# A change to a kernel

A Trainium2 kernel in Tile for eight cores. Each change is traced through the code before it is run; then its result is given, and at the end why.

## The inputs

From the reference program:

~~~python
kernel_name = 'mk_seq_preln_d1_jaxref_r4_b820ba'
~~~

The reference program's inputs, by name, type and shape, before any split over the cores:

~~~text
L0_attn_x: bfloat16 [4, 1024, 256]
L0_attn_wq: bfloat16 [256, 256]
L0_attn_bq: bfloat16 [256]
L0_attn_wk: bfloat16 [256, 256]
L0_attn_bk: bfloat16 [256]
L0_attn_wv: bfloat16 [256, 256]
L0_attn_bv: bfloat16 [256]
L0_attn_wo: bfloat16 [256, 256]
L0_attn_bo: bfloat16 [256]
L0_ffn_wqkv: bfloat16 [2, 256, 1536]
L0_ffn_q_scale: bfloat16 [2, 64]
L0_ffn_k_scale: bfloat16 [2, 64]
L0_ffn_wo: bfloat16 [2, 512, 256]
L0_ffn_ln_g: bfloat16 [2, 256]
L0_ffn_ln_b: bfloat16 [2, 256]
L0_ffn_w1: bfloat16 [2, 256, 1364]
L0_ffn_b1: bfloat16 [2, 1364]
L0_ffn_w2: bfloat16 [2, 682, 256]
L0_ffn_b2: bfloat16 [2, 256]
~~~

## The kernel

This version passes the check below. Parts that the changes do not touch are left out, as marked.

~~~python
import numpy as np
import ml_dtypes
import concourse.bass as bass
import concourse.tile as tile
from concourse import mybir
from concourse.libnrt import (
    PhysicalAddress,
    get_dma_mask_from_physical,
    logical_to_physical_core_id,
)
F32 = mybir.dt.float32
BF = mybir.dt.bfloat16
AF = mybir.ActivationFunctionType
OP = mybir.AluOpType
POOL = mybir.EngineType.Pool
GROUPS = [list(range(8))]
HID = 682
C0 = 32
NT = C0 + 640
LN2 = float(np.log(2.0))
def input_shard_spec():
    hb = "hbm"
    return {
        "L0_attn_x": (("core_a", "core_b"), None, None),
        "L0_attn_wq": (None, hb),
        "L0_attn_wk": (None, hb),
        "L0_attn_wv": (None, hb),
        "L0_attn_bq": (hb,),
        "L0_attn_bk": (hb,),
        "L0_attn_bv": (hb,),
    }
def _bf(a):
    return np.ascontiguousarray(a.astype(np.float32)).astype(ml_dtypes.bfloat16)
def _consts():
    p = np.arange(128)
    ident = np.eye(128)
    ones = np.full((128, 128), 1.0 / 256.0)
    blk = (p[:, None] // 32 == np.arange(4)[None, :]).astype(np.float64)
    one_col = np.ones((128, 128))
    key, qry = p[:, None], p[None, :]
    mask = np.concatenate([np.where(key >= qry, 0.0, -1e9), np.where(key <= qry, 0.0, -1e9)], axis=1)
    cap = np.where(key <= qry, 3e38, 0.0)
    fixed = np.concatenate([ident, ones, blk, one_col, mask, cap], axis=1)
    half = np.arange(0, 64, 2, dtype=np.float64)
    inv_freq = 1.0 / 10000.0 ** (half / 64.0)
    t = np.arange(-128, 512, dtype=np.float64)
    ang = inv_freq[:, None] * t[None, :]
    base = (half + 0.4 * 64) / (1.4 * 64)
# ... lines 49 to 52 left out
    tab = np.tile(tab, (4, 1, 1))
# ... lines 54 to 58 left out
def _peer(arm, rank):
    base = arm.logical - arm.logical % 8
    phys = logical_to_physical_core_id(base + rank, arm.node_id_4, trn_type="TRN2")
    pa = PhysicalAddress.from_phys(phys)
    return pa, get_dma_mask_from_physical(arm.pa.phys, phys)
# ... lines 64 to 77 left out
def _program(tc, ins, outs, consts, pid, par, gp, safe):
    nc = tc.nc
    V, A, P, T, S = nc.vector, nc.scalar, nc.gpsimd, nc.tensor, nc.sync
# ... lines 81 to 84 left out
    cp = es.enter_context(tc.sbuf_pool(name="const", bufs=1))
    wk2 = es.enter_context(tc.sbuf_pool(name="work", bufs=2))
    wk5 = es.enter_context(tc.sbuf_pool(name="work5", bufs=5))
    wk4 = es.enter_context(tc.sbuf_pool(name="work4", bufs=4))
    psS = es.enter_context(tc.psum_pool(name="psS", bufs=2))
    ps3 = es.enter_context(tc.psum_pool(name="ps3", bufs=3))
    psA = es.enter_context(tc.psum_pool(name="psA", bufs=1))
    def pS():
        return psS.tile([128, 2, 512], F32, name="pS")
    def pm(shape=None, dt=F32):
        return ps3.tile(shape or [128, 512], dt, name="pm", tag="m")
    pq = pm
    A.preload_act_table_set("natural_log_exp_and_others")
    inv = None if safe else gp.tile([128, 128], F32, name="inv")
    xt = cp.tile([128, 8, 256], BF, name="xt")
    xv = x[0].rearrange("(w p) d -> p w d", p=128)
    fix = cp.tile([128, 772], BF, name="fix")
    ident, ones, blk, onec = fix[:, 0:128], fix[:, 128:256], fix[:, 256:260], fix[:, 260:388]
    maskt = fix[:, 388:644]
    causal = fix[:, 644:772]
    wa = cp.tile([128, 3, 2, 128], BF, name="wa")
    for j in range(4):
        S.dma_start(out=xt[:, 2 * j : 2 * j + 2, :], in_=xv[:, 2 * j : 2 * j + 2, :])
    A.dma_start(out=fix[:], in_=d_fix[:, :])
    for i, n in enumerate(("wq", "wk", "wv")):
        A.dma_start(out=wa[:, i], in_=ins["L0_attn_" + n][:, :].rearrange("(c p) d -> p c d", p=128))
    vrow = cp.tile([1, 5120], BF, name="vrow", tag="vg")
    voff = {}
    cur = 0
    for n in ("attn_bq", "attn_bk", "attn_bo", "ffn_q_scale", "ffn_k_scale", "ffn_ln_g", "ffn_ln_b", "ffn_b2", "ffn_b1"):
        ap = ins["L0_" + n]
        size = int(np.prod(ap.shape))
        src = ap[:] if len(ap.shape) == 1 else ap[:, :].flatten()
        (P if n in ("attn_bq", "attn_bk") else S).dma_start(out=vrow[0:1, cur : cur + size], in_=src.unsqueeze(0))
        voff[n] = cur
        cur += size
    bvb = cp.tile([128, 128], BF, name="bvb")
    P.dma_start(out=bvb[:], in_=ins["L0_attn_bv"][:].unsqueeze(0).to_broadcast([128, 128]))
    hsel = cp.tile([128, 8], F32, name="hsel")
    P.dma_start(out=hsel[:], in_=d_hsel[:, :])
    hm = cp.tile([128, 1], F32, name="hm")
    S.dma_start(out=hm[:], in_=d_hm[bass.ds(pid, 1), :, :].rearrange("o p f -> (o p) f"))
    xo = cp.tile([128, 5, 256], BF, name="xo")
    S.dma_start(out=xo[:, 0, :], in_=x[0, bass.ds(par * 384, 128), :])
# ... lines 129 to 131 left out
    xrow = cp.tile([1, 256], BF, name="xrow")
    S.dma_start(out=xrow[:], in_=x[0, bass.ds(par * 383, 1), :])
    woa = cp.tile([128, 2, 256], BF, name="woa")
    S.dma_start(out=woa[:], in_=ins["L0_attn_wo"][:, :].rearrange("(c p) d -> p c d", p=128))
    wv = cp.tile([128, 2, 2, 512], BF, name="wv")
    wtmp = [cp.tile([128, 2, 1024], BF, name=f"wtmp{l}", tag="wtmp") for l in range(2)]
    wo = cp.tile([128, 2, 4, 256], BF, name="wo")
    w1 = cp.tile([128, 2, 2, 1364], BF, name="w1")
    w2 = cp.tile([128, 2, 6, 256], BF, name="w2")
    tab = cp.tile([128, 4, 640], BF, name="tab")
    S.dma_start(out=tab[:], in_=d_tab[:, :, :])
    for l in range(2):
# ... lines 144 to 146 left out
        S.dma_start(out=wv[:, l], in_=wsrc[:, :, 1024:1536])
        S.dma_start(out=w1[:, l], in_=ins["L0_ffn_w1"][l].rearrange("(c p) d -> p c d", p=128))
        S.dma_start(out=wo[:, l], in_=ins["L0_ffn_wo"][l].rearrange("(c p) d -> p c d", p=128))
        S.dma_start(
            out=w2[:, l, 0:5], in_=ins["L0_ffn_w2"][l, 0:640, :].rearrange("(c p) d -> p c d", p=128)
        )
        S.dma_start(out=w2[0:42, l, 5], in_=ins["L0_ffn_w2"][l, 640:682, :])
    def col(dst, off, width=128, start=True, stop=True):
        T.matmul(dst, lhsT=vrow[0:1, off : off + width], rhs=onec[0:1, 0:1], start=start, stop=stop)
    ca = cp.tile([128, 4], F32, name="ca")
    pc = pm([128, 4])
    col(pc[:, 0:1], voff["attn_bq"])
    col(pc[:, 1:2], voff["attn_bk"])
    col(pc[:, 2:3], voff["attn_bo"])
    col(pc[:, 3:4], voff["attn_bo"] + 128)
    V.tensor_scalar(out=ca[:, 0:1], in0=pc[:, 0:1], scalar1=0.25, scalar2=None, op0=OP.mult)
    V.tensor_copy(out=ca[:, 1:4], in_=pc[:, 1:4])
    eps = cp.tile([128, 1], F32, name="eps")
    V.memset(eps[:], 1e-5)
    rb = cp.tile([128, 1], F32, name="rb")
    V.memset(rb[:], 8.0 * LN2)
    va = cp.tile([128, 8, 8, 17], BF, name="va")
    P.memset(va[:], 1.0)
    zt = cp.tile([128, 2, 1024], BF, name="zt")
    kT = cp.tile([128, 1024], BF, name="kT")
    qv = cp.tile([128, 8, 1024], BF, name="qv", tag="qv")
    def prologue(b):
        for j in (2 * b, 2 * b + 1):
            mv = wk2.tile([128, 2, 2], F32, name="mv")
            for i in range(2):
                st = wk2.tile([128, 6], F32, name="st")
                V.bn_stats(out=st[:], in_=xt[:, 2 * j + i, :])
                V.bn_aggr(out=mv[:, i, :], in_=st[:])
            rs = wk2.tile([128, 2], F32, name="rs")
            A.activation(out=rs[:], in_=mv[:, :, 1], func=AF.Ln, bias=eps[:])
            A.activation(out=rs[:], in_=rs[:], func=AF.Exp, scale=-0.5)
            zp = pm([128, 2, 256], BF)
            for i in range(2):
                z = wk2.tile([128, 256], BF, name="z")
                V.tensor_scalar(
                    out=z[:], in0=xt[:, 2 * j + i, :], scalar1=mv[:, i, 0:1], scalar2=rs[:, i : i + 1],
                    op0=OP.subtract, op1=OP.mult,
                )
                for c in range(2):
                    T.transpose(
                        out=zp[:, c, i * 128 : i * 128 + 128], in_=z[:, c * 128 : c * 128 + 128], identity=ident
                    )
            A.copy(out=zt[:, :, j * 256 : j * 256 + 256], in_=zp[:])
        sl = slice(b * 512, b * 512 + 512)
        pk = pq()
        for c in range(2):
            T.matmul(pk[:], lhsT=wa[:, 1, c, :], rhs=zt[:, c, sl], start=c == 0, stop=c == 1)
        A.activation(out=kT[:, sl], in_=pk[:], func=AF.Identity, bias=ca[:, 1:2])
        pqq = pq()
        for c in range(2):
            T.matmul(pqq[:], lhsT=wa[:, 0, c, :], rhs=zt[:, c, sl], start=c == 0, stop=c == 1)
        qt = wk2.tile([128, 512], BF, name="qt")
        A.activation(out=qt[:], in_=pqq[:], func=AF.Identity, bias=ca[:, 0:1], scale=0.25)
        for v in range(8):
            V.tensor_scalar(
                out=qv[:, v, b * 512 + 256 : b * 512 + 512], in0=qt[:, 256:512], scalar1=hsel[:, v : v + 1],
                scalar2=None, op0=OP.mult,
            )
        for v in range(8):
# ... lines 211 to 227 left out
    ot_own = cp.tile([128, 1024], BF, name="ot_own")
    acc = {}
    def stir(ap, n, rhs=None):
        for _ in range(n):
            T.matmul(ap, lhsT=ident, rhs=fix[:, 0 : ap.shape[-1]] if rhs is None else rhs, start=True, stop=True, skip_group_check=True)
    def warm(n):
        t = pS()
        for i in range(n):
            stir(t[:, i % 2, :], 1)
    def max_a(qi):
        mx = wk2.tile([128, 8], F32, name="mx")
# ... lines 239 to 252 left out
    def scores_a(qi, kb):
# ... lines 254 to 268 left out
        pe = wk4.tile([128, 8, 128], BF, name="pe", tag="pex")
        A.activation(out=pe[:], in_=s[:].rearrange("p j (v q) -> p (j v) q", v=4), func=AF.Exp)
# ... lines 271 to 273 left out
    def values_a(pe, qi, kb):
        if qi not in acc:
            acc[qi] = (psA.tile([128, 8, 17], F32, name="pa"), [0])
        po, count = acc[qi]
# ... lines 278 to 286 left out
    def finish_a(qi, po):
        rc = wk2.tile([128, 8], F32, name="rc")[:] if safe else inv[:, 8 * qi : 8 * qi + 8]
        V.reciprocal(out=rc, in_=po[:, :, 16])
        on = wk2.tile([128, 8, 16], BF, name="on")
        V.tensor_tensor(
            out=on[:], in0=po[:, :, 0:16], in1=rc.unsqueeze(2).to_broadcast([128, 8, 16]), op=OP.mult
        )
        op_ = pq([128, 128], BF)
        T.transpose(out=op_[:], in_=on[:].rearrange("p h d -> p (h d)"), identity=ident)
        V.tensor_copy(out=ot_own[:, qi * 128 : qi * 128 + 128], in_=op_[:])
    ot_own = cp.tile([128, 1024], BF, name="ot_own")
    pending = []
    blocks = [(qi, kb) for qi in (3, 2, 0, 4, 1, 5, 6, 7) for kb in [qi] + list(range(qi))]
    def attend_a(n, flush=False):
        for _ in range(n):
            qi, kb = blocks.pop(0)
            pending.append((scores_a(qi, kb), qi, kb))
            if len(pending) > 2:
                values_a(*pending.pop(0))
        while flush and pending:
            values_a(*pending.pop(0))
    ot = cp.tile([128, 2, NT], BF, name="ot")
    P.memset(ot[:, :, 0 : C0 + 128], 0.0)
    def exchange_a(w):
# ... lines 311 to 314 left out
        with tc.collective(replica_groups=GROUPS, shared_outs=shared, sems=1, alternate_barrier_sems=True) as cc:
            (sem,) = cc.sems
            for arm in tc.SwitchCoreId([POOL]):
                r = arm.logical % 8
                h = r % 2
                def parts(dst):
                    g = w - 1 + 4 * (dst % 2)
                    out_ = [(here, slice(128 * g, 128 * g + 128))]
                    if w == 1 and dst % 2:
                        out_.append((slice(0, C0 + 128), slice(384 - C0, 512)))
                    return out_
# ... lines 326 to 335 left out
    lc = []
    rot = cp.tile([128, 2, 2, 2, 2, 640], BF, name="rot", tag="big")
    qsx = cp.tile([1, 2, 2, 2, 4, 32], BF, name="qsx")
    wp = cp.tile([128, 2, 2, 4, 2, 4, 32], BF, name="wp")
    def layer_constants(l):
# ... lines 341 to 368 left out
        cl = cp.tile([128, 10], F32, name=f"cl{l}")
        V.tensor_copy(out=cl[:], in_=pc[:])
        pb = pm([128, 12])
        for i in range(12):
            o = (i // 6) * HID + (i % 6) * 128
            w = 128 if i % 6 < 5 else 42
            col(pb[0:w, i : i + 1], voff["ffn_b1"] + l * 1364 + o, w)
        b1 = cp.tile([128, 12], F32, name=f"b1{l}")
        for g in range(2):
            V.tensor_copy(out=b1[:, 6 * g : 6 * g + 5], in_=pb[:, 6 * g : 6 * g + 5])
            V.tensor_copy(out=b1[0:42, 6 * g + 5 : 6 * g + 6], in_=pb[0:42, 6 * g + 5 : 6 * g + 6])
        tcs, tss = rot[:, l, 0], rot[:, l, 1]
        for k in range(2):
            for ab in range(2):
                V.tensor_scalar(
                    out=tcs[:, ab, k, :], in0=tab[:, 2 * k, :], scalar1=cl[:, 2 * k + ab : 2 * k + ab + 1], scalar2=None,
                    op0=OP.mult,
                )
                V.tensor_scalar(
                    out=tss[:, ab, k, :], in0=tab[:, 2 * k + 1, :], scalar1=cl[:, 2 * k + 1 - ab : 2 * k + 2 - ab],
                    scalar2=-1.0 if ab == 0 else 1.0, op0=OP.mult, op1=OP.mult,
                )
        lc.append((cl, b1, tcs, tss))
    x1 = cp.tile([128, 2, NT], BF, name="x1")
    u0 = cp.tile([128, 2, NT], BF, name="u0", tag="u")
    def lnorm(src, dst, n, runs=1, stirred=None):
        cut = (lambda t: t.rearrange("p (r m) -> p r m", r=runs)) if runs > 1 else (lambda t: t)
        pmn = pm([128, n])
        for c in range(2):
            T.matmul(cut(pmn[:]), lhsT=ones, rhs=src[c], start=c == 0, stop=c == 1)
        xc = wk2.tile([128, 2, n], BF, name="xc", tag=f"xc{n}")
        for c in range(2):
            V.tensor_tensor(out=cut(xc[:, c, :]), in0=src[c], in1=cut(pmn[:]), op=OP.subtract)
        sq = wk2.tile([128, 2, n], BF, name="lsq", tag=f"lsq{n}")
        V.tensor_tensor(out=sq[:], in0=xc[:], in1=xc[:], op=OP.mult)
        pvr = pm([128, n])
        for c in range(2):
            T.matmul(pvr[:], lhsT=ones, rhs=sq[:, c, :], start=c == 0, stop=c == 1)
        if stirred is not None:
            stir(stirred[0], stirred[1], xc[:].rearrange("p c n -> p (c n)"))
        lr = wk2.tile([128, n], F32, name="lr", tag=f"lr{n}")
        A.activation(out=lr[:], in_=pvr[:], func=AF.Ln, bias=eps[:])
        lr2 = wk2.tile([128, n], BF, name="lr2", tag=f"lr2{n}")
        A.activation(out=lr2[:], in_=lr[:], func=AF.Exp, scale=-0.5)
        V.tensor_tensor(out=dst, in0=xc[:], in1=lr2[:].unsqueeze(1).to_broadcast([128, 2, n]), op=OP.mult)
    def join_a(w):
        t0, n = (C0 - 1, 129) if w == 0 else (C0 + 128 * w, 128)
        py = pq([128, 2, n])
        for c in range(2):
            for k in range(2):
                T.matmul(
                    py[:, c, :], lhsT=woa[:, k, c * 128 : c * 128 + 128], rhs=ot[:, k, t0 : t0 + n],
                    start=k == 0, stop=False,
                )
            if w == 0:
                T.matmul(py[:, c, 0:1], lhsT=xrow[0:1, c * 128 : c * 128 + 128], rhs=onec[0:1, 0:1], start=False, stop=False)
                T.matmul(py[:, c, 1:129], lhsT=xo[:, 0, c * 128 : c * 128 + 128], rhs=ident, start=False, stop=True)
            else:
                T.matmul(py[:, c, :], lhsT=xo[:, w, c * 128 : c * 128 + 128], rhs=ident, start=False, stop=True)
            V.tensor_scalar(
                out=x1[:, c, t0 : t0 + n], in0=py[:, c, :], scalar1=ca[:, 2 + c : 3 + c], scalar2=None, op0=OP.add
            )
        lnorm([x1[:, c, t0 : t0 + n] for c in range(2)], u0[:, :, t0 : t0 + n], n)
        if w == 0:
            V.tensor_scalar(
                out=u0[:, :, t0 : t0 + n], in0=u0[:, :, t0 : t0 + n], scalar1=hm[:], scalar2=None, op0=OP.mult
            )
    vb = []
    for i in range(5):
        t = cp.tile([128, 8, 65], BF, name=f"vb{i}")
# ... lines 439 to 442 left out
    xout = cp.tile([128, 4, 256], BF, name="xout")
    def sh(u, t0, n):
        return [u[:, 0, t0 : t0 + n], u[:, 1, t0 - 1 : t0 - 1 + n]]
    def pair_send(pairs):
        with tc.collective(
            replica_groups=GROUPS, shared_outs=[d for d, _ in pairs], sems=1, alternate_barrier_sems=True
        ) as cc:
            (sem,) = cc.sems
            for arm in tc.SwitchCoreId([POOL]):
                r = arm.logical % 8
                pa, mask = _peer(arm, r ^ 1)
                n = 0
                for d, s_ in pairs:
                    cc.remote_dma(d, s_, remote_sem=sem, pid=pa.pnc, routing_id=pa.rid, dma_engine_mask=mask)
                    n += _peer_mask(arm, r ^ 1, r)
                cc.wait_inc(sem, n, acquire=[d for d, _ in pairs])
    kr = [None] * 5
    uns = [cp.tile([128, 2, NT], BF, name=f"ua{l}") for l in range(2)]
    st = {}
    def proj1(l, u, w):
        k0 = 1 if w == 0 else 0
        h = sh(u, C0 + 128 * w, 128)
        qs_sb = wk5.tile([128, 2, 2, 2, 128], BF, name="qs_sb")
        for k in range(k0, 2):
            pt = pm([128, 2, 2, 128])
            for ab in range(2):
                for hg in range(2):
                    for c in range(2):
                        lt = wp[:, l, c, 2 * k + hg, ab].rearrange("p h d -> p (h d)")
                        T.matmul(pt[:, ab, hg, :], lhsT=lt, rhs=h[c], start=c == 0, stop=c == 1)
            A.copy(out=qs_sb[:, :, k], in_=pt[:])
        ks = slice(k0, 2)
        sq = wk2.tile([128, 2, 2, 2, 128], BF, name="sq")
        V.tensor_tensor(out=sq[:, :, ks], in0=qs_sb[:, :, ks], in1=qs_sb[:, :, ks], op=OP.mult)
        st[w] = (k0, ks, qs_sb, sq)
    def proj2(l, w, warmers=0):
        k0, ks, qs_sb, sq = st[w]
        bank = pm()
        stir(bank[:], warmers)
        pss = bank[:, 0:16].rearrange("p (k g h) -> p k g h", k=2, g=2)
        for k in range(k0, 2):
            for hg in range(2):
                for ab in range(2):
                    T.matmul(pss[:, k, hg, :], lhsT=sq[:, ab, k, hg, :], rhs=blk, start=ab == 0, stop=ab == 1)
        rr = wk2.tile([128, 2, 2, 4], F32, name="rr")
        V.tensor_scalar(out=rr[:, ks], in0=pss[:, ks], scalar1=1e-24, scalar2=None, op0=OP.max)
        A.activation(out=rr[:, ks], in_=rr[:, ks], func=AF.Ln, scale=65536.0)
        rbf = wk2.tile([128, 2, 2, 4, 32], BF, name="rbf")
        A.activation(
            out=rbf[:, ks].rearrange("p k g h d -> p (k g h) d"),
            in_=rr[:, ks].rearrange("p k g h -> p (k g h)").unsqueeze(2).to_broadcast([128, 8 * (2 - k0), 32]),
            func=AF.Exp, scale=-0.5, bias=rb[:],
        )
        st[w] = (k0, ks, qs_sb, rbf)
    def proj3(l, w, pool=False):
        k0, ks, qs_sb, rbf = st[w]
        cl, b1, tcs, tss = lc[l]
        prb = pm([128, 2, 2, 128], BF)
        for k in range(k0, 2):
            for hg in range(2):
                T.transpose(out=prb[:, k, hg, :], in_=rbf[:, k, hg].rearrange("p h d -> p (h d)"), identity=ident)
        qn = wk2.tile([128, 2, 2, 2, 128], BF, name="qn")
        t1 = wk2.tile([128, 2, 2, 2, 128], BF, name="t1")
        t2 = wk2.tile([128, 2, 2, 2, 128], BF, name="t2")
        qr = wk5.tile([128, 2, 2, 2, 128], BF, name="qr")
        ts_ = slice(128 * w, 128 * w + 128)
        nk = 2 - k0
        for ab in range(2):
            V.tensor_tensor(out=qn[:, ab, ks], in0=qs_sb[:, ab, ks], in1=prb[:, ks], op=OP.mult)
        for ab in range(2):
            V.tensor_tensor(
                out=t1[:, ab, ks], in0=qn[:, ab, ks],
                in1=tcs[:, ab, ks, ts_].unsqueeze(2).to_broadcast([128, nk, 2, 128]), op=OP.mult,
            )
            (P if pool else V).tensor_tensor(
                out=t2[:, ab, ks], in0=qn[:, 1 - ab, ks],
                in1=tss[:, ab, ks, ts_].unsqueeze(2).to_broadcast([128, nk, 2, 128]), op=OP.mult,
            )
        V.tensor_tensor(out=qr[:, :, ks], in0=t1[:, :, ks], in1=t2[:, :, ks], op=OP.add)
        kr[w] = qr
    def projv(l, u, w):
        h = sh(u, C0 + 128 * w, 128)
        pvv = pm()
        for c in range(2):
            T.matmul(pvv[:], lhsT=h[c], rhs=wv[:, l, c, :], start=c == 0, stop=c == 1)
        A.copy(out=vb[w][:, :, 0:64], in_=pvv[:].rearrange("p (h d) -> p h d", d=64))
    def absent(t):
        T.matmul(
            t.rearrange("p (g m) -> p g m", g=2)[:, :, 0:128], lhsT=onec,
            rhs=nohalo[:].unsqueeze(1).to_broadcast([128, 2, 128]), start=False, stop=False, skip_group_check=True,
        )
    def max_b(l, w):
# ... lines 535 to 547 left out
        mx = wk2.tile([128, 4, 2], F32, name="mxb")
# ... lines 549 to 564 left out
    if safe:
        nohalo = cp.tile([128, 128], BF, name="nohalo")
        V.tensor_scalar(out=nohalo[:], in0=onec, scalar1=hm[:], scalar2=-1.0, op0=OP.mult, op1=OP.add)
        V.tensor_scalar(out=nohalo[:], in0=nohalo[:], scalar1=1e9 / 128, scalar2=None, op0=OP.mult)
    def att1(w, warmers=0, pool=False, l=0):
        if safe:
            pool = False
            max_b(l, w)
        qr = kr[w]
        sc = [pS(), pS()]
        for t in sc:
            for j in range(warmers):
                stir(t[:, j, :], 1)
        for g in range(2):
            for b in range(2):
                for ab in range(2):
                    for hp in range(4):
                        rows = slice(32 * hp, 32 * hp + 32)
                        T.matmul(
                            sc[hp // 2][:, hp % 2, 256 * g + 128 * b : 256 * g + 128 * b + 128],
                            lhsT=kr[w - 1 + b][rows, ab, 1, g, :], rhs=qr[rows, ab, 0, g, :],
                            start=ab == 0 and b == 0 and g == 0, stop=pool and ab == 1 and b == 0,
                            tile_position=(32 * hp, 0), skip_group_check=True,
                        )
        pexs = []
        for hh in range(2):
            for j in range(2):
                for g in range(2):
                    if pool and g == 1:
                        continue
                    rows = sc[hh][:, j, :].rearrange("p (g m) -> p g m", g=2)
                    if pool:
                        T.matmul(
                            rows[:, :, 128:256], lhsT=ident, rhs=maskt[:, 128:256].unsqueeze(1).to_broadcast([128, 2, 128]),
                            start=False, stop=True, skip_group_check=True,
                        )
                    elif g == 0:
                        T.matmul(
                            rows, lhsT=ident, rhs=maskt.unsqueeze(1).to_broadcast([128, 2, 256]),
                            start=False, stop=True, skip_group_check=True,
                        )
                if safe:
                    if w == 1:
                        absent(sc[hh][:, j, :])
                    T.matmul(
                        sc[hh][:, j, :].rearrange("p (g b m) -> p g b m", g=2, b=2), lhsT=onec,
                        rhs=hn[l][:].rearrange("p c (j g m) -> p (c j) g m", g=2, m=128)[:, 2 * hh + j].unsqueeze(2).to_broadcast([128, 2, 2, 128]),
                        start=False, stop=True, skip_group_check=True,
                    )
            pex = wk4.tile([128, 2, 2, 2, 128], BF, name="pex")
            A.activation(out=pex[:].rearrange("p j g b i -> p j (g b i)"), in_=sc[hh][:], func=AF.Exp)
            if pool:
                far = pex[:].rearrange("p j g b i -> p (j g) b i")[:, :, 0, :]
                P.affine_select(
                    out=far, in_=far, pattern=[[0, 4], [-1, 128]], compare_op=OP.is_ge, fill=0.0, base=0,
                    channel_multiplier=1,
                )
            pexs.append(pex)
        st["p", w] = pexs
    def att2(w, warmers=0, l=0):
        pexs = st["p", w]
        on = wk2.tile([128, 8, 64], BF, name="onb")
        for g in range(2):
            bank = pm()
            stir(bank[:, 0:260], warmers)
            po = bank[:, 0:260].rearrange("p (h d) -> p h d", h=4)
            for hp in range(4):
                for b in range(2):
                    T.matmul(
                        po[:, hp, :], lhsT=pexs[hp // 2][:, hp % 2, g, b, :], rhs=vb[w - 1 + b][:, 4 * g + hp, :],
                        start=b == 0, stop=b == 1,
                    )
            slot = 64 + 32 * l + 8 * (w - 1) + 4 * g
            rc = wk2.tile([128, 4], F32, name="rcb")[:] if safe else inv[:, slot : slot + 4]
            V.reciprocal(out=rc, in_=po[:, :, 64])
            V.tensor_tensor(
                out=on[:, 4 * g : 4 * g + 4, :], in0=po[:, :, 0:64],
                in1=rc.unsqueeze(2).to_broadcast([128, 4, 64]), op=OP.mult,
            )
        st["o", w] = on
    def att3(l, u, w, warmers=0):
        un = uns[l]
        t0 = C0 + 128 * w
        onf = st["o", w][:].rearrange("p h d -> p (h d)")
        pot = pq([128, 4, 128], BF)
        for c in range(4):
            T.transpose(out=pot[:, c, :], in_=onf[:, c * 128 : c * 128 + 128], identity=ident)
        oT = wk2.tile([128, 4, 128], BF, name="oT")
        A.copy(out=oT[:], in_=pot[:])
        bank = pm([128, 256])
        stir(bank[:], warmers)
        py = bank[:].rearrange("p (c t) -> p c t", c=2)
        for c in range(2):
            for k in range(4):
                T.matmul(
                    py[:, c, :], lhsT=wo[:, l, k, c * 128 : c * 128 + 128], rhs=oT[:, k, :], start=k == 0, stop=k == 3
                )
        V.tensor_tensor(out=un[:, :, t0 : t0 + 128], in0=py[:], in1=u[:, :, t0 : t0 + 128], op=OP.add)
    def send_shift(l):
        rx = cp.tile([128, 32], BF, name=f"rx{l}")
        pair_send([(rx[:], uns[l][:, 1, NT - 32 : NT])])
        V.tensor_scalar(
            out=uns[l][:, 1, C0 + 127 : C0 + 128], in0=rx[:, 31:32], scalar1=hm[:], scalar2=None, op0=OP.mult
        )
    hn = [cp.tile([128, 2, 512], BF, name=f"hn{l}", tag="hn") for l in range(2)]
    gt = [None, None]
    u2 = cp.tile([128, 2, NT], BF, name="u2", tag="u")
    sres = cp.tile([128, 2, 512], BF, name="sres")
    def ffn_norm(l, ws, p, stirred=None):
        un, n = uns[l], 128
        step = 128 * (ws[1] - ws[0])
        def two(c, shift):
            t0 = C0 + 128 - shift
            if step == 128:
                return un[:, c, t0 + 128 * (ws[0] - 1) : t0 + 128 * (ws[0] + 1)]
            own = un[:, c, t0 : t0 + 512].rearrange("p (r m) -> p r m", m=128)
            return own[:, ws[0] - 1 : ws[1] : step // 128, :]
        dst = hn[l][:, :, p : p + 256]
        lnorm([two(0, 0), two(1, 1)], dst, 256, 1 if step == 128 else 2, stirred)
        for c in range(2):
            V.tensor_scalar(
                out=dst[:, c], in0=dst[:, c], scalar1=lc[l][0][:, 4 + c : 5 + c], scalar2=lc[l][0][:, 6 + c : 7 + c],
                op0=OP.mult, op1=OP.add,
            )
    def ffn_gate(l, first):
        cl, b1, _, _ = lc[l]
        gt[l] = cp.tile([128, 6, 512], BF, name=f"gt{l}", tag="vg")
        for i in range(6):
            n = 128 if i < 5 else 42
            pab = first if i == 0 else pS()
            for g in (1, 0):
                o = g * HID + i * 128
                for c in range(2):
                    T.matmul(pab[0:n, g, :], lhsT=w1[:, l, c, o : o + n], rhs=hn[l][:, c, :], start=c == 0, stop=c == 1)
            ge = wk2.tile([128, 512], BF, name="ge")
            A.activation(out=ge[0:n, :], in_=pab[0:n, 1, :], func=AF.Gelu, bias=b1[0:n, 6 + i : 7 + i])
            V.scalar_tensor_tensor(
                out=gt[l][0:n, i, :], in0=pab[0:n, 0, :], scalar=b1[0:n, i : i + 1], in1=ge[0:n, :],
                op0=OP.add, op1=OP.mult,
            )
    def ffn_out0(hf):
        own = slice(256 * hf, 256 * hf + 256)
        runs = [(2, 0, 256)] if hf == 0 else [(4, 128, 128), (1, 0, 128)]
        for c in range(2):
            py = pq([128, 256])
            for i in range(6):
                n = 128 if i < 5 else 42
                T.matmul(
                    py[:], lhsT=w2[0:n, 0, i, c * 128 : c * 128 + 128], rhs=gt[0][0:n, i, own], start=i == 0, stop=i == 5
                )
            for w, p, n in runs:
                loc = slice(C0 + 128 * w, C0 + 128 * w + n)
                V.scalar_tensor_tensor(
                    out=u2[:, c, loc], in0=py[:, p : p + n], scalar=lc[0][0][:, 8 + c : 9 + c],
                    in1=uns[0][:, c, loc], op0=OP.add, op1=OP.add,
                )
    def final_residual():
        for c in range(2):
            V.scalar_tensor_tensor(
                out=sres[:, c, :], in0=uns[1][:, c, C0 + 128 : NT], scalar=lc[1][0][:, 8 + c : 9 + c],
                in1=x1[:, c, C0 + 128 : NT], op0=OP.add, op1=OP.add,
            )
    def ffn_out1(w):
        py = pq([128, 256])
        for i in range(6):
            n = 128 if i < 5 else 42
            T.matmul(
                py[:], lhsT=gt[1][0:n, i, w * 128 : w * 128 + 128], rhs=w2[0:n, 1, i, :], start=i == 0, stop=i == 5
            )
            if i == 0:
                for c in range(2):
                    T.matmul(
                        py[:, c * 128 : c * 128 + 128], lhsT=sres[:, c, w * 128 : w * 128 + 128], rhs=ident,
                        start=False, stop=False, skip_group_check=True,
                    )
        A.copy(out=xout[:, w, :], in_=py[:])
    ov = out[:, :, :].rearrange("b (h w p) d -> p (b h) w d", h=2, p=128)
    def finish(order):
        for w in order:
            ffn_out1(w)
        with tc.collective(
            replica_groups=GROUPS, shared_outs=[gath[:, :, w] for w in order], sems=4, alternate_barrier_sems=True
        ) as cc:
            for arm in tc.SwitchCoreId([POOL]):
                r = arm.logical % 8
                pa, mask = _peer(arm, 0)
                for w, sem in zip(order, cc.sems):
                    cc.remote_dma(
                        gath[:, r, w], xout[:, w], remote_sem=sem, pid=pa.pnc, routing_id=pa.rid, dma_engine_mask=mask
                    )
                if r == 0:
                    for w, sem in zip(order, cc.sems):
                        cc.wait_inc(sem, sum(_peer_mask(arm, q, 0) for q in range(8)), acquire=[gath[:, :, w]])
        for i, w in enumerate(order):
            (S, A)[i % 2].dma_start(out=ov[:, :, w], in_=gath[:, :, w])
    def check_sums():
        lim = gp.tile([128, 4], F32, name="lim")
        mine = gp.tile([128, 2], BF, name="mine")
        every = gp.tile([128, 8, 2], BF, name="every")
        V.tensor_reduce(out=lim[:, 0:1], in_=inv[:], axis=mybir.AxisListType.X, op=OP.max)
        V.tensor_reduce(out=lim[:, 1:2], in_=inv[:], axis=mybir.AxisListType.X, op=OP.min)
        V.tensor_scalar(out=lim[:, 2:3], in0=lim[:, 0:1], scalar1=1e25, scalar2=None, op0=OP.is_le)
        V.tensor_scalar(out=lim[:, 3:4], in0=lim[:, 1:2], scalar1=1e-30, scalar2=None, op0=OP.is_ge)
        V.tensor_tensor(
            out=mine[:], in0=lim[:, 2:3].to_broadcast([128, 2]), in1=lim[:, 3:4].to_broadcast([128, 2]), op=OP.mult
        )
        with tc.collective(replica_groups=GROUPS, shared_outs=[every[:]], sems=1, alternate_barrier_sems=True) as cc:
            (sem,) = cc.sems
            cc.remote_dma_broadcast_einops(every[:], mine[:], remote_sem=sem, repeat="R p f -> S p R f")
            cc.wait_inc(sem, 16, acquire=[every[:]])
        pf = pm([128, 16])
        T.matmul(pf[:], lhsT=onec, rhs=every[:].rearrange("p r f -> p (r f)"), start=True, stop=True)
        tot = gp.tile([1, 2], F32, name="tot")
        V.tensor_reduce(out=tot[:, 0:1], in_=pf[0:1, 0:16:2], axis=mybir.AxisListType.X, op=OP.add)
        bad = gp.tile([1, 1], mybir.dt.int32, name="bad")
        V.tensor_scalar(out=bad[:], in0=tot[:, 0:1], scalar1=-1.0, scalar2=1024.0, op0=OP.mult, op1=OP.add)
        return bad[0:1, 0:1]
    if safe:
        prologue(0)
# ... lines 784 to 789 left out
        for l, u in ((0, u0), (1, u2)):
            for w in range(5):
                if l == 0:
                    join_a(w)
                proj1(l, u, w)
                proj2(l, w)
                projv(l, u, w)
                proj3(l, w)
                if w:
                    att1(w, l=l)
                    att2(w, l=l)
                    att3(l, u, w)
            send_shift(l)
            if l == 0:
                ffn_norm(0, (2, 3), 0)
                ffn_norm(0, (1, 4), 256)
                ffn_gate(0, pS())
                ffn_out0(0)
                ffn_out0(1)
                rh = cp.tile([128, 2, 160], BF, name="rh")
                pair_send([(rh[:, c, :], u2[:, c, NT - 160 : NT]) for c in range(2)])
                V.tensor_scalar(out=u2[:, :, 0 : C0 + 128], in0=rh[:], scalar1=hm[:], scalar2=None, op0=OP.mult)
        gath = cp.tile([128, 8, 4, 256], BF, name="gath", tag="big")
        P.memset(gath[:], 0.0)
        ffn_norm(1, (3, 4), 256)
        ffn_norm(1, (1, 2), 0)
        final_residual()
        ffn_gate(1, pS())
        finish((3, 2, 1, 0))
        es.close()
        return None
    manual = lambda: tc.manual_schedule(engines={mybir.EngineType.Activation})
    prologue(0)
    warm(10)
    attend_a(4)
# ... lines 825 to 831 left out
    attend_a(5)
    proj1(0, u0, 0)
    proj1(0, u0, 1)
    attend_a(3, flush=True)
    exchange_a(2)
    layer_constants(1)
    proj2(0, 0)
    projv(0, u0, 0)
    proj2(0, 1)
    proj3(0, 0)
    projv(0, u0, 1)
    join_a(2)
    attend_a(3)
# ... lines 845 to 849 left out
    proj2(0, 2)
    projv(0, u0, 2)
    attend_a(3)
    proj3(0, 2)
    proj1(0, u0, 3)
    att1(1)
    attend_a(3)
    att2(1)
    proj2(0, 3)
    projv(0, u0, 3)
    attend_a(2, flush=True)
    exchange_a(4)
    att1(2, 0, True)
    proj3(0, 3)
    att3(0, u0, 1)
    join_a(4)
    att2(2)
    proj1(0, u0, 4)
    att1(3, 0, True)
    proj2(0, 4, 1)
    att3(0, u0, 2)
    projv(0, u0, 4)
    att2(3)
    proj3(0, 4)
    att3(0, u0, 3)
    att1(4, 0, True)
    with manual():
        ffn_norm(0, (2, 3), 0)
        att2(4)
        att3(0, u0, 4)
        send_shift(0)
        first = pS()
        ffn_norm(0, (1, 4), 256, (first[:, 0, :], 5))
        ffn_gate(0, first)
        ffn_out0(0)
        A.preload_act_table_set("natural_log_exp_and_others")
        proj1(1, u2, 3)
        ffn_out0(1)
        rh = cp.tile([128, 2, 160], BF, name="rh")
        pair_send([(rh[:, c, :], u2[:, c, NT - 160 : NT]) for c in range(2)])
        proj1(1, u2, 4)
        proj2(1, 3)
    V.tensor_scalar(out=u2[:, :, 0 : C0 + 128], in0=rh[:], scalar1=hm[:], scalar2=None, op0=OP.mult)
    proj1(1, u2, 2)
    proj2(1, 4)
    proj3(1, 3, True)
    proj1(1, u2, 1)
    proj2(1, 2)
    proj3(1, 4, True)
    projv(1, u2, 3)
    projv(1, u2, 4)
    proj1(1, u2, 0)
    proj2(1, 1)
    proj3(1, 2, True)
    att1(4, 0, True, l=1)
    projv(1, u2, 2)
    proj2(1, 0)
    att2(4, l=1)
    proj3(1, 1, True)
    att1(3, 0, True, l=1)
    projv(1, u2, 1)
    att3(1, u2, 4)
    send_shift(1)
    proj3(1, 0, True)
    att2(3, l=1)
    att1(2, 0, True, l=1)
    projv(1, u2, 0)
    att3(1, u2, 3)
    att2(2, l=1)
    att1(1, 0, True, l=1)
    gath = cp.tile([128, 8, 4, 256], BF, name="gath", tag="big")
    P.memset(gath[:], 0.0)
    att3(1, u2, 2)
    with manual():
        ffn_norm(1, (3, 4), 256)
        att2(1, l=1)
        att3(1, u2, 1)
        first = pS()
        ffn_norm(1, (1, 2), 0, (first[:, 0, :], 5))
        final_residual()
        bad = check_sums()
        ffn_gate(1, first)
        finish((3, 2, 1, 0))
    es.close()
    return bad
def _peer_mask(arm, src, dst):
    base = arm.logical - arm.logical % 8
    ps = logical_to_physical_core_id(base + src, arm.node_id_4, trn_type="TRN2")
    pd = logical_to_physical_core_id(base + dst, arm.node_id_4, trn_type="TRN2")
    return bin(get_dma_mask_from_physical(ps, pd)).count("1")
~~~

## The check

Each version is built for the chip and then run in the instruction-level simulator with its race detector on. The run must end, and the outputs must be finite and agree with the reference within bounds. A version can fail by a data race, a semaphore race, a deadlock, NaN or inf, wrong values, a read of memory that it has not written, or a refusal by the build. The simulator fills memory that was never written with NaN and refuses most reads of bytes that still belong to an earlier tile. Tile gives a tile its slot at its first write; tiles of one tag take their slots in the order in which the code first writes them, while other ready work may be reordered; a deadlock over slots is found when the kernel is built. The race detector takes semaphore waits and drains, with what follows from them, as order. Queue order serves between TensorE's matmuls and transposes, except in the row-tile case below; on another engine it does not order a compute instruction's write after an earlier compute instruction's read, whatever the distance. It also counts as data races, when nothing orders them, two engines on one PSUM bank and 32-partition quadrant, reads included; two matmuls from different row tiles of one tiling mode into one bank and quadrant; and two Pool instructions in which different Q7 cores both read or both write the same 16 partitions, the cores being counted from each operand's start partition. A wait on an engine's compute instruction covers its earlier compute instructions. Most reads of SBUF or PSUM bytes last written under another tensor's name are refused, padding included.

## Change 1, to the kernel above

~~~diff
--- before.py
+++ after.py
@@ -17,7 +17,6 @@
 HID = 682
 C0 = 32
 NT = C0 + 640
-LN2 = float(np.log(2.0))
 def input_shard_spec():
     hb = "hbm"
     return {
@@ -94,7 +93,7 @@
     def pm(shape=None, dt=F32):
         return ps3.tile(shape or [128, 512], dt, name="pm", tag="m")
     pq = pm
-    A.preload_act_table_set("natural_log_exp_and_others")
+    A.preload_act_table_set("exp_and_others")
     inv = None if safe else gp.tile([128, 128], F32, name="inv")
     xt = cp.tile([128, 8, 256], BF, name="xt")
     xv = x[0].rearrange("(w p) d -> p w d", p=128)
@@ -161,10 +160,8 @@
     col(pc[:, 3:4], voff["attn_bo"] + 128)
     V.tensor_scalar(out=ca[:, 0:1], in0=pc[:, 0:1], scalar1=0.25, scalar2=None, op0=OP.mult)
     V.tensor_copy(out=ca[:, 1:4], in_=pc[:, 1:4])
-    eps = cp.tile([128, 1], F32, name="eps")
-    V.memset(eps[:], 1e-5)
-    rb = cp.tile([128, 1], F32, name="rb")
-    V.memset(rb[:], 8.0 * LN2)
+    mhalf = cp.tile([128, 1], F32, name="mhalf")
+    V.memset(mhalf[:], -0.5)
     va = cp.tile([128, 8, 8, 17], BF, name="va")
     P.memset(va[:], 1.0)
     zt = cp.tile([128, 2, 1024], BF, name="zt")
@@ -178,8 +175,8 @@
                 V.bn_stats(out=st[:], in_=xt[:, 2 * j + i, :])
                 V.bn_aggr(out=mv[:, i, :], in_=st[:])
             rs = wk2.tile([128, 2], F32, name="rs")
-            A.activation(out=rs[:], in_=mv[:, :, 1], func=AF.Ln, bias=eps[:])
-            A.activation(out=rs[:], in_=rs[:], func=AF.Exp, scale=-0.5)
+            V.tensor_scalar(out=rs[:], in0=mv[:, :, 1], scalar1=1e-5, scalar2=None, op0=OP.add)
+            P.tensor_tensor(out=rs[:], in0=rs[:], in1=mhalf[:].to_broadcast([128, 2]), op=OP.pow)
             zp = pm([128, 2, 256], BF)
             for i in range(2):
                 z = wk2.tile([128, 256], BF, name="z")
@@ -391,26 +388,35 @@
         lc.append((cl, b1, tcs, tss))
     x1 = cp.tile([128, 2, NT], BF, name="x1")
     u0 = cp.tile([128, 2, NT], BF, name="u0", tag="u")
-    def lnorm(src, dst, n, runs=1, stirred=None):
+    def lnorm(src, dst, n, runs=1):
         cut = (lambda t: t.rearrange("p (r m) -> p r m", r=runs)) if runs > 1 else (lambda t: t)
+        size = "S" if n < 130 else "L"
+        room = 129 if n < 130 else 258
         pmn = pm([128, n])
         for c in range(2):
             T.matmul(cut(pmn[:]), lhsT=ones, rhs=src[c], start=c == 0, stop=c == 1)
-        xc = wk2.tile([128, 2, n], BF, name="xc", tag=f"xc{n}")
+        xc = wk2.tile([128, 2, room], BF, name="xc", tag="xc" + size)[:, :, 0:n]
         for c in range(2):
             V.tensor_tensor(out=cut(xc[:, c, :]), in0=src[c], in1=cut(pmn[:]), op=OP.subtract)
-        sq = wk2.tile([128, 2, n], BF, name="lsq", tag=f"lsq{n}")
-        V.tensor_tensor(out=sq[:], in0=xc[:], in1=xc[:], op=OP.mult)
-        pvr = pm([128, n])
-        for c in range(2):
-            T.matmul(pvr[:], lhsT=ones, rhs=sq[:, c, :], start=c == 0, stop=c == 1)
-        if stirred is not None:
-            stir(stirred[0], stirred[1], xc[:].rearrange("p c n -> p (c n)"))
-        lr = wk2.tile([128, n], F32, name="lr", tag=f"lr{n}")
-        A.activation(out=lr[:], in_=pvr[:], func=AF.Ln, bias=eps[:])
-        lr2 = wk2.tile([128, n], BF, name="lr2", tag=f"lr2{n}")
-        A.activation(out=lr2[:], in_=lr[:], func=AF.Exp, scale=-0.5)
-        V.tensor_tensor(out=dst, in0=xc[:], in1=lr2[:].unsqueeze(1).to_broadcast([128, 2, n]), op=OP.mult)
+        sq = wk2.tile([128, 2, room], BF, name="lsq", tag="lsq" + size)[:, :, 0:n]
+        V.tensor_tensor(out=sq, in0=xc, in1=xc, op=OP.mult)
+        cols = [(o, 128) for o in range(n % 128, n, 128)]
+        if n % 128:
+            cols.append((0, n % 128))
+        pvr = pm([128, len(cols)])
+        for i, (o, _) in enumerate(cols):
+            for c in range(2):
+                T.matmul(pvr[:, i : i + 1], lhsT=sq[:, c, o : o + 128], rhs=ones[:, 0:1], start=c == 0, stop=c == 1)
+        var = wk2.tile([128, 3], F32, name="var")[:, 0 : len(cols)]
+        V.tensor_scalar(out=var, in0=pvr[:], scalar1=1e-5, scalar2=None, op0=OP.add)
+        rstd = wk2.tile([128, 3], BF, name="rstd")[:, 0 : len(cols)]
+        P.tensor_tensor(out=rstd, in0=var, in1=mhalf[:].to_broadcast([128, len(cols)]), op=OP.pow)
+        prs = pm([128, n])
+        for i, (o, m) in enumerate(cols):
+            T.matmul(
+                prs[:, o : o + m], lhsT=rstd[:, i : i + 1].to_broadcast([128, 128]), rhs=ident[:, 0:m], start=True, stop=True
+            )
+        V.tensor_tensor(out=dst, in0=xc, in1=prs[:].unsqueeze(1).to_broadcast([128, 2, n]), op=OP.mult)
     def join_a(w):
         t0, n = (C0 - 1, 129) if w == 0 else (C0 + 128 * w, 128)
         py = pq([128, 2, n])
@@ -486,12 +492,12 @@
                     T.matmul(pss[:, k, hg, :], lhsT=sq[:, ab, k, hg, :], rhs=blk, start=ab == 0, stop=ab == 1)
         rr = wk2.tile([128, 2, 2, 4], F32, name="rr")
         V.tensor_scalar(out=rr[:, ks], in0=pss[:, ks], scalar1=1e-24, scalar2=None, op0=OP.max)
-        A.activation(out=rr[:, ks], in_=rr[:, ks], func=AF.Ln, scale=65536.0)
+        rr2 = rr[:, ks].rearrange("p k g h -> p (k g h)")
+        P.tensor_tensor(out=rr2, in0=rr2, in1=mhalf[:].to_broadcast([128, 8 * (2 - k0)]), op=OP.pow)
         rbf = wk2.tile([128, 2, 2, 4, 32], BF, name="rbf")
-        A.activation(
+        A.copy(
             out=rbf[:, ks].rearrange("p k g h d -> p (k g h) d"),
             in_=rr[:, ks].rearrange("p k g h -> p (k g h)").unsqueeze(2).to_broadcast([128, 8 * (2 - k0), 32]),
-            func=AF.Exp, scale=-0.5, bias=rb[:],
         )
         st[w] = (k0, ks, qs_sb, rbf)
     def proj3(l, w, pool=False):
@@ -670,50 +676,61 @@
     gt = [None, None]
     u2 = cp.tile([128, 2, NT], BF, name="u2", tag="u")
     sres = cp.tile([128, 2, 512], BF, name="sres")
-    def ffn_norm(l, ws, p, stirred=None):
-        un, n = uns[l], 128
-        step = 128 * (ws[1] - ws[0])
-        def two(c, shift):
-            t0 = C0 + 128 - shift
-            if step == 128:
-                return un[:, c, t0 + 128 * (ws[0] - 1) : t0 + 128 * (ws[0] + 1)]
-            own = un[:, c, t0 : t0 + 512].rearrange("p (r m) -> p r m", m=128)
-            return own[:, ws[0] - 1 : ws[1] : step // 128, :]
-        dst = hn[l][:, :, p : p + 256]
-        lnorm([two(0, 0), two(1, 1)], dst, 256, 1 if step == 128 else 2, stirred)
+    def pick(t, chunk):
+        if chunk is not None:
+            return t[:, chunk[0] : chunk[0] + chunk[1]]
+        return t.rearrange("p (r m) -> p r m", m=128)[:, 0:4:3, :]
+    def flat(t, chunk):
+        return t if chunk is not None else t.rearrange("p (r m) -> p r m", m=128)
+    def count(chunk):
+        return 256 if chunk is None else chunk[1]
+    def ffn_norm(l, chunk):
+        un, n = uns[l], count(chunk)
+        src = [pick(un[:, c, C0 + 128 - c : C0 + 640 - c], chunk) for c in range(2)]
+        if chunk is not None:
+            dst = hn[l][:, :, chunk[0] : chunk[0] + n]
+        else:
+            dst = wk2.tile([128, 2, 258], BF, name="lsq", tag="lsqL")[:, :, 0:n]
+        lnorm(src, dst, n, 1 if chunk is not None else 2)
         for c in range(2):
             V.tensor_scalar(
-                out=dst[:, c], in0=dst[:, c], scalar1=lc[l][0][:, 4 + c : 5 + c], scalar2=lc[l][0][:, 6 + c : 7 + c],
-                op0=OP.mult, op1=OP.add,
-            )
-    def ffn_gate(l, first):
+                out=pick(hn[l][:, c, :], chunk), in0=flat(dst[:, c, :], chunk), scalar1=lc[l][0][:, 4 + c : 5 + c],
+                scalar2=lc[l][0][:, 6 + c : 7 + c], op0=OP.mult, op1=OP.add,
+            )
+    def ffn_gate(l, chunk):
         cl, b1, _, _ = lc[l]
-        gt[l] = cp.tile([128, 6, 512], BF, name=f"gt{l}", tag="vg")
+        m = count(chunk)
+        if gt[l] is None:
+            gt[l] = cp.tile([128, 6, 512], BF, name=f"gt{l}", tag="vg")
         for i in range(6):
             n = 128 if i < 5 else 42
-            pab = first if i == 0 else pS()
+            pab = pS()
             for g in (1, 0):
                 o = g * HID + i * 128
                 for c in range(2):
-                    T.matmul(pab[0:n, g, :], lhsT=w1[:, l, c, o : o + n], rhs=hn[l][:, c, :], start=c == 0, stop=c == 1)
-            ge = wk2.tile([128, 512], BF, name="ge")
-            A.activation(out=ge[0:n, :], in_=pab[0:n, 1, :], func=AF.Gelu, bias=b1[0:n, 6 + i : 7 + i])
+                    T.matmul(
+                        flat(pab[0:n, g, 0:m], chunk), lhsT=w1[:, l, c, o : o + n], rhs=pick(hn[l][:, c, :], chunk),
+                        start=c == 0, stop=c == 1,
+                    )
+            ge = wk2.tile([128, 258], BF, name="ge")
+            A.activation(out=ge[0:n, 0:m], in_=pab[0:n, 1, 0:m], func=AF.Gelu, bias=b1[0:n, 6 + i : 7 + i])
             V.scalar_tensor_tensor(
-                out=gt[l][0:n, i, :], in0=pab[0:n, 0, :], scalar=b1[0:n, i : i + 1], in1=ge[0:n, :],
-                op0=OP.add, op1=OP.mult,
-            )
-    def ffn_out0(hf):
-        own = slice(256 * hf, 256 * hf + 256)
-        runs = [(2, 0, 256)] if hf == 0 else [(4, 128, 128), (1, 0, 128)]
-        for c in range(2):
-            py = pq([128, 256])
+                out=pick(gt[l][0:n, i, :], chunk), in0=flat(pab[0:n, 0, 0:m], chunk), scalar=b1[0:n, i : i + 1],
+                in1=flat(ge[0:n, 0:m], chunk), op0=OP.add, op1=OP.mult,
+            )
+    def ffn_out0(chunk):
+        m = count(chunk)
+        runs = [(0, m, chunk[0])] if chunk is not None else [(128, 128, 384), (0, 126, 0)]
+        for c in range(2):
+            py = pq([128, m])
             for i in range(6):
                 n = 128 if i < 5 else 42
                 T.matmul(
-                    py[:], lhsT=w2[0:n, 0, i, c * 128 : c * 128 + 128], rhs=gt[0][0:n, i, own], start=i == 0, stop=i == 5
-                )
-            for w, p, n in runs:
-                loc = slice(C0 + 128 * w, C0 + 128 * w + n)
+                    flat(py[:], chunk), lhsT=w2[0:n, 0, i, c * 128 : c * 128 + 128], rhs=pick(gt[0][0:n, i, :], chunk),
+                    start=i == 0, stop=i == 5,
+                )
+            for p, n, tok in runs:
+                loc = slice(C0 + 128 + tok, C0 + 128 + tok + n)
                 V.scalar_tensor_tensor(
                     out=u2[:, c, loc], in0=py[:, p : p + n], scalar=lc[0][0][:, 8 + c : 9 + c],
                     in1=uns[0][:, c, loc], op0=OP.add, op1=OP.add,
@@ -743,7 +760,7 @@
         for w in order:
             ffn_out1(w)
         with tc.collective(
-            replica_groups=GROUPS, shared_outs=[gath[:, :, w] for w in order], sems=4, alternate_barrier_sems=True
+            replica_groups=GROUPS, shared_outs=[gath[:, :, w] for w in order], sems=2, alternate_barrier_sems=True
         ) as cc:
             for arm in tc.SwitchCoreId([POOL]):
                 r = arm.logical % 8
@@ -801,21 +818,21 @@
                     att3(l, u, w)
             send_shift(l)
             if l == 0:
-                ffn_norm(0, (2, 3), 0)
-                ffn_norm(0, (1, 4), 256)
-                ffn_gate(0, pS())
-                ffn_out0(0)
-                ffn_out0(1)
+                for chunk in ((126, 258), None):
+                    ffn_norm(0, chunk)
+                    ffn_gate(0, chunk)
+                    ffn_out0(chunk)
                 rh = cp.tile([128, 2, 160], BF, name="rh")
                 pair_send([(rh[:, c, :], u2[:, c, NT - 160 : NT]) for c in range(2)])
                 V.tensor_scalar(out=u2[:, :, 0 : C0 + 128], in0=rh[:], scalar1=hm[:], scalar2=None, op0=OP.mult)
         gath = cp.tile([128, 8, 4, 256], BF, name="gath", tag="big")
         P.memset(gath[:], 0.0)
-        ffn_norm(1, (3, 4), 256)
-        ffn_norm(1, (1, 2), 0)
         final_residual()
-        ffn_gate(1, pS())
-        finish((3, 2, 1, 0))
+        for chunk in ((256, 256), (0, 256)):
+            ffn_norm(1, chunk)
+            ffn_gate(1, chunk)
+        finish((3, 2))
+        finish((1, 0))
         es.close()
         return None
     manual = lambda: tc.manual_schedule(engines={mybir.EngineType.Activation})
@@ -873,63 +890,66 @@
     proj3(0, 4)
     att3(0, u0, 3)
     att1(4, 0, True)
+    first, rest = (126, 258), None
     with manual():
-        ffn_norm(0, (2, 3), 0)
+        ffn_norm(0, first)
         att2(4)
         att3(0, u0, 4)
         send_shift(0)
-        first = pS()
-        ffn_norm(0, (1, 4), 256, (first[:, 0, :], 5))
         ffn_gate(0, first)
-        ffn_out0(0)
-        A.preload_act_table_set("natural_log_exp_and_others")
+        ffn_norm(0, rest)
+        ffn_out0(first)
+        proj1(1, u2, 2)
         proj1(1, u2, 3)
-        ffn_out0(1)
+        proj2(1, 2)
+        ffn_gate(0, rest)
+        A.preload_act_table_set("exp_and_others")
+        ffn_out0(rest)
         rh = cp.tile([128, 2, 160], BF, name="rh")
         pair_send([(rh[:, c, :], u2[:, c, NT - 160 : NT]) for c in range(2)])
-        proj1(1, u2, 4)
         proj2(1, 3)
+    proj1(1, u2, 4)
+    proj3(1, 2)
+    proj3(1, 3)
+    proj1(1, u2, 1)
+    proj2(1, 4)
+    projv(1, u2, 2)
+    projv(1, u2, 3)
+    att1(3, 0, True, l=1)
     V.tensor_scalar(out=u2[:, :, 0 : C0 + 128], in0=rh[:], scalar1=hm[:], scalar2=None, op0=OP.mult)
-    proj1(1, u2, 2)
-    proj2(1, 4)
-    proj3(1, 3, True)
-    proj1(1, u2, 1)
-    proj2(1, 2)
-    proj3(1, 4, True)
-    projv(1, u2, 3)
+    proj2(1, 1)
+    proj3(1, 4)
     projv(1, u2, 4)
     proj1(1, u2, 0)
-    proj2(1, 1)
-    proj3(1, 2, True)
+    att2(3, l=1)
     att1(4, 0, True, l=1)
-    projv(1, u2, 2)
+    proj3(1, 1)
     proj2(1, 0)
+    projv(1, u2, 1)
+    att3(1, u2, 3)
     att2(4, l=1)
-    proj3(1, 1, True)
-    att1(3, 0, True, l=1)
-    projv(1, u2, 1)
+    att1(2, 0, True, l=1)
+    proj3(1, 0)
+    projv(1, u2, 0)
     att3(1, u2, 4)
     send_shift(1)
-    proj3(1, 0, True)
-    att2(3, l=1)
-    att1(2, 0, True, l=1)
-    projv(1, u2, 0)
-    att3(1, u2, 3)
     att2(2, l=1)
     att1(1, 0, True, l=1)
+    att3(1, u2, 2)
     gath = cp.tile([128, 8, 4, 256], BF, name="gath", tag="big")
-    P.memset(gath[:], 0.0)
-    att3(1, u2, 2)
+    for w in (3, 2, 1, 0):
+        P.memset(gath[:, :, w], 0.0)
     with manual():
-        ffn_norm(1, (3, 4), 256)
+        ffn_norm(1, (256, 256))
         att2(1, l=1)
         att3(1, u2, 1)
-        first = pS()
-        ffn_norm(1, (1, 2), 0, (first[:, 0, :], 5))
+        ffn_gate(1, (256, 256))
+        ffn_norm(1, (0, 256))
         final_residual()
         bad = check_sums()
-        ffn_gate(1, first)
-        finish((3, 2, 1, 0))
+        finish((3, 2))
+        ffn_gate(1, (0, 256))
+        finish((1, 0))
     es.close()
     return bad
 def _peer_mask(arm, src, dst):
~~~

### Trace

1. Hunks in order.
   - `LN2`, `eps` and `rb` go; `mhalf` [128,1] F32 arrives. The table preload becomes `exp_and_others`.
   - `prologue`: `rs` is now (var+1e-5) pow -0.5, by V then P.
   - `lnorm`: the tags become `xcS/xcL`, `lsqS/lsqL`, `var`, `rstd`; PSUM tiles `pvr` [128,len] and `prs` [128,n] use tag `m`; `stirred` goes.
   - `proj2`: P pow and `A.copy` replace Ln and Exp.
   - `ffn_norm`, `ffn_gate`, `ffn_out0` work by chunk: (126,258) or None, and for layer 1 (256,256) and (0,256).
   - `finish`: `sems=2`, called twice.
   - Safe path: chunk loops.
   - Fast path: layer-1 calls reordered, `proj3` without `pool`, `gath` memset in four parts.

2. `mhalf` and the removed names. `V.memset(mhalf[:], -0.5)` stands before `prologue` and before every P pow. Printed uses of `eps` and `rb` are all replaced; part of `prologue`, `max_a`, `max_b` is left out, so uses there cannot be seen. The pow operands are SBUF on both sides, so the skill's GPSIMD page, which denies that engine PSUM, is kept: `var` and `rr` are first moved out of PSUM by V. Whether `pow` is accepted on Pool, the Trainium skill does not say. All operands start at partition 0, so each Q7 core keeps its own 16 partitions, even in place.

3. `proj2` value. Before: exp(-0.5·ln(65536x) + 8·ln2) = x^-0.5 · 2^-8 · 2^8. Now max(x,1e-24)^-0.5. For k0=1, `rr2` spans 8 columns and the broadcast exponent also spans 8; for k0=0, 16 and 16. These are equal.

4. `lnorm` columns.
   - n=128: `cols`=[(0,128)].
   - n=129: [(1,128),(0,1)].
   - n=256: [(0,128),(128,128)].
   - n=258: [(2,128),(130,128),(0,2)], three columns, the width of `var` and `rstd`.

   For n=258, i=2, lhsT is `sq[:, c, 0:128]`, so partition 0 holds token 0; then `prs[:, 0:2]` takes `rstd[:,2]` through `ident[:,0:2]`, giving tokens 0 and 1. Each `pvr` column finishes (c=0 start, c=1 stop) before the next start, so the bank-wide clearing of bits that the skill's PSUM page describes harms no open group. Each V instruction has at most one PSUM input. `prs` at 258 fp32 is 1032 bytes, inside one bank.

5. Does `dst` of tag `lsqL`, asked for before `sq` of that tag, block itself? Slots go by first write: `sq` is written first and `dst` last, with two buffers. `dst` gets the second, and `sq` is by then only waiting for its release. No cycle.

6. Chunk cover, layer 0. The first chunk takes own tokens 126..383; None takes 0..127 and 384..511. Shifted reads in the first chunk: `un[:,1]` from C0+127+126 = 285 to 542, covered by `att3` of w=1..3, which write 160..543. None starts at index 159 for c=1, which `send_shift(0)` writes before `ffn_norm(0, rest)`. `ffn_out0(first)` writes `u2` at 286..543; `rest` writes 544..671 and 160..285. Together: 160..671 exactly. `gt` and `hn` columns 126 and 127 are rewritten by the rest chunk, but after their first-chunk readers in the code, and Tile tracks that dependency.

7. Layer-1 chunks. (256,256) needs `uns[1]` c=1 from index 415, which `att3(1, u2, 2)` (416..543 is w=3, 288..415 is w=2) supplies. (0,256) follows `send_shift(1)` and `att3(1, u2, 1)`. `final_residual` comes before `finish((3, 2))`. For `finish`, two semaphores match two entries of `order`, and the second collective's `gath` slices are disjoint from the first's.

8. Rotating tiles in the new order. `sq` and `rbf`, two buffers each: outstanding w=2,3; then 4,1; then 0, at most two. `pex`, four buffers and two per `att1`: each `att1` comes after the `att2` two places back. `kr`: `att1(3)` needs kr[2], kr[3], both made before it; `att1(1)` needs kr[0], made by `proj3(1, 0)`. `gath` takes the slot of `rot`, whose last reader `proj3(1, 0)` is above the memsets.

9. The moved readers of `u2`. Who writes the bytes each `proj1(1, u2, w)` reads? `sh` gives `u[:, 0, t0 : t0 + n]` and `u[:, 1, t0 - 1 : t0 - 1 + n]`.
   - w=2: t0=288, reads c0 288..415 and c1 287..414; `ffn_out0(first)` wrote 286..543. Covered.
   - w=3: t0=416, c1 from 415 to 542. Covered.
   - w=4: t0=544, c1 from 543; after `ffn_out0(rest)`. Covered.
   - w=1: t0=160, c0 160..287, c1 159..286.

   Index 159 lies below everything `ffn_out0` writes (160 upward). Its only printed writer is `V.tensor_scalar(out=u2[:, :, 0 : C0 + 128], in0=rh[:], ...)`, which writes 0..159.

10. Order of that write. The new text reads `proj1(1, u2, 1)`, `proj2(1, 4)`, `projv(1, u2, 2)`, `projv(1, u2, 3)`, `att1(3, 0, True, l=1)`, and only then the `V.tensor_scalar` on `u2[:, :, 0 : C0 + 128]`. In the old text the halo write preceded all of w=2 and w=1. Tile takes dependencies from code order, so the later write becomes a write after this read, never its producer; no schedule can put it first.

11. Could an earlier write cover index 159 of `u2`? `u2` has tag `u` in a pool of one buffer, shared with `u0`. `u0` wrote its index 159 in `join_a(0)` (t0=31, n=129, so 31..159), under another name. `u2` takes the slot at its first write, in `ffn_out0(first)`; omitted schedule lines lie before that, while `u0` is live, and cannot write `u2`. So `T.matmul(... rhs=h[c] ...)` for c=1, w=1, reads 128 partitions of a column holding `u0`'s bytes, refused by the check. This stands.

12. The safe path writes `u2[:, :, 0 : C0 + 128]` before its layer-1 loop, so only the fast path is hit; `w=0` and both `projv` readers of the halo come after the write.

13. Weighing. The stale read at `u2[:, 1, 159]` by `proj1(1, u2, 1)` is certain on every schedule of the fast path. Pool `pow` and the zero-step `rstd` operand are only unknowns, ranked below it. The forecast is that the simulator refuses this read, of bytes still belonging to `u0`.

Verdict before the run: it reads memory that it has not written, or goes out of bounds (chance of passing: 4 in 100).

### Result

The version read memory that it had not written, or went out of bounds.

~~~text
concourse.bass_interp.WorkerFailure: Worker process crashed during simulation: 1 (exit code 1), 2 (exit code 1), 3 (exit code 1), 4 (exit code 1), 5 (exit code 1), 6 (exit code 1), 7 (exit code 1), 8 (exit code 1)
Worker 1 raised RuntimeError: Attempt to read data for sbuf tensor u2_215 (id: 47) accessed memory that's potentially conflicting with
- u0_198 (line 390, id: 36)
(The other workers' errors are in this exception's `raised`, and on stderr.)
~~~

## Trying a fix

Steps 9 to 11 found this fault: the message's `u2_215` is `u2`, and `u0_198` is the earlier `u` tile still owning column 159. The repair moves `proj1(1, u2, 1)` below the halo write, leaving `att1(3, 0, True, l=1)` ahead of the exchange.

~~~diff
--- before.py
+++ after.py
@@ -912,5 +912,4 @@
     proj3(1, 2)
     proj3(1, 3)
-    proj1(1, u2, 1)
     proj2(1, 4)
     projv(1, u2, 2)
@@ -918,4 +917,5 @@
     att1(3, 0, True, l=1)
     V.tensor_scalar(out=u2[:, :, 0 : C0 + 128], in0=rh[:], scalar1=hm[:], scalar2=None, op0=OP.mult)
+    proj1(1, u2, 1)
     proj2(1, 1)
     proj3(1, 4)
~~~

The halo write covers columns 0 to 159 of `u2` before window 1 reads 159, and windows 2 to 4 need no halo. The order of windows through `proj1` stays 2, 3, 4, 1, 0, so `sq` and `qs_sb` rotate as before, with fewer `sq` tiles outstanding. The remaining risk is a fault hidden behind the early stop, such as Pool `pow`, the chunked norm or the two `finish` collectives; none shows in the code. Chance of passing: 87 in 100.

The patched version passed the check.

The run confirms the moved read as the fault; the patched version was not run on a chip. The patch cures it, giving up only the earlier place of `proj1(1, u2, 1)`. "leaving `att1(3, 0, True, l=1)` ahead of the exchange" is false: `pair_send` for `rh` stands above that call, which is ahead of the halo write only. Placing that write directly above `proj1(1, u2, 1)` would also serve.

## Why change 1 failed

The check's rule decides: most reads of bytes last written under another tensor's name are refused, and this matmul's read is one of them. Tile takes dependencies in code order, so a write placed later cannot serve the read. In the starting kernel the halo write stood before `proj1(1, u2, 2)` and `proj1(1, u2, 1)`.

On a chip (not run) the shifted half of w=1's first token would be projected from layer 0's normalised `u0` value instead of the halo: harm, by the code, on the cores whose `hm` is not zero.

The trace in hindsight. The forecast was right, by the real cause: steps 9 to 11 decided it, and their numbers hold.

Step 2 left Pool `pow` open; the patched version passing settles that the build accepts it.

To carry over. When calls that read a tensor are moved ahead of a write to it, such as a halo write, work out all the indices each call reads, shifted slices included, and confirm that the writer of each, under that tensor's name, already stands above it, above all where the tensor shares a one-buffer tag.
